# A change to a kernel

A Trainium2 kernel in raw Bass. Each change is traced through the code before it is run; then its result is given, and at the end why.

## The kernel

This version passes the check below. Parts that the changes do not touch are left out, as marked.

~~~python
from contextlib import ExitStack
import numpy as np
import concourse.bass as bass
from concourse import mybir
F32 = mybir.dt.float32
BF16 = mybir.dt.bfloat16
I32 = mybir.dt.int32
U8 = mybir.dt.uint8
ALU = mybir.AluOpType
ACT = mybir.ActivationFunctionType
AX = mybir.AxisListType
P = 128
D = 128
B = 4
S = 256
QT = S // P
S2 = 512
CT = S2 // P
EPS = 1e-5
MASKED = -1e30
STRIP = 32
class Steps:
    def __init__(self, sem, names, begun=0):
        self.sem, self.names, self.turn, self.begun = sem, list(names), 0, begun
        self.place = {n: begun + k + 1 for k, n in enumerate(self.names)}
        assert len(self.place) == len(self.names)
    def end(self, name):
        assert self.names[self.turn % len(self.names)] == name, (self.names[self.turn % len(self.names)], name)
        self.turn += 1
        return self.sem, 1
    def done(self, name, turn=0):
        return self.sem, turn * len(self.names) + self.place[name]
    def passed(self, turn):
        return self.sem, turn * len(self.names) + self.begun
# ... lines 35 to 37 left out
    of = chip.lasting.get(name)
    chip.lasting[name] = Steps(of.sem, names, of.begun + of.turn) if of else Steps(chip.stay.enter_context(chip.nc.semaphore(name)), names)
    return chip.lasting[name]
def fp(handle):
    return handle[tuple(slice(None) for _ in handle.shape)]
# ... lines 43 to 49 left out
        sb = lambda n, s: ctx.enter_context(nc.sbuf_tensor(f"{label}_{n}", s, F32))
# ... lines 51 to 53 left out
        self.rstd = sb("rstd", [P, QT])
def tail_dve(nc, eng, chip, t, dve, pool, turn, addend, residual, seq=None, of=""):
# ... lines 56 to 59 left out
        last = nc.vector.bn_stats(t.stats[:, q, :], t.y[:, q, :])
# ... lines 61 to 64 left out
        last = nc.vector.bn_aggr(t.mv[:, q, :], t.stats[:, q, :])
# ... lines 66 to 68 left out
        last = nc.vector.tensor_scalar(chip.x_tok[:, seq, q, :], t.y[:, q, :], t.mv[:, q, 0:1], t.rstd[:, q:q + 1],
                                       ALU.subtract, ALU.mult)
    last.then_inc(*dve.end("normed" + of))
def tail_pool(nc, eng, chip, t, dve, pool, turn, of=""):
    eng.wait_ge(*dve.done("var" + of, turn))
    nc.gpsimd.tensor_tensor(fp(t.rstd), t.mv[:, :, 1], chip.eps[:, 0:QT], ALU.add).then_inc(*pool.end("vareps" + of))
    eng.wait_ge(*pool.done("vareps" + of, turn))
    nc.gpsimd.tensor_tensor(fp(t.rstd), fp(t.rstd), chip.neghalf[:, 0:QT], ALU.pow).then_inc(*pool.end("rstd" + of))
# ... lines 77 to 82 left out
        self.sem, self.value = sem, 0
    def begin(self, by):
        self.before, self.by = self.value, by
# ... lines 86 to 96 left out
        self.count, self.names, self.turn = count, list(names), 0
        self.place = {n: k for k, n in enumerate(self.names)}
        assert len(self.place) == len(self.names)
    def end(self, name):
        assert self.names[self.turn] == name, (self.names[self.turn], name)
        self.turn += 1
        return self.count.one()
    def done(self, name):
        return self.count.of(self.place[name])
def counted(chip, name, by=1):
    if name not in chip.counts:
        chip.counts[name] = Count(chip.stay.enter_context(chip.nc.semaphore(name)))
# ... lines 109 to 114 left out
    def __init__(self, nc, chip, ctx, label, NH, NK, turn_at=None):
        sb = lambda n, s, dt=F32: ctx.enter_context(nc.sbuf_tensor(f"{label}_{n}", s, dt))
# ... lines 117 to 120 left out
        self.last = self.U - 1
# ... lines 122 to 126 left out
        self.shift = sb("shift", [2 * STRIPS, 2, S])
# ... lines 128 to 133 left out
        self.turned, self.shifted, self.shift_in = count("turned"), count("shifted"), count("shift_in", 16)
        self.scoredT, self.exped = count("scoredT"), count("exped")
        self.summed, self.copied = count("summed"), count("copied")
        self.headed, self.inverted, self.attended = count("headed"), count("inverted"), count("attended")
# ... lines 138 to 171 left out
        for at in range(0, P, STRIP):
            eng.dma_start(h.q[at:at + h.hd, :, b, :], q1[at:at + STRIP, i, n * S:(n + 1) * S]).then_inc(*h.heads_in[b].landed())
        for at in range(0, P, STRIP):
            eng.dma_start(h.k[at:at + h.hd, :, b, :], k1[at:at + STRIP, i, n * h.NK:(n + 1) * h.NK]).then_inc(*h.heads_in[b].landed())
def strips_shift(sp, h, between=None):
# ... lines 177 to 194 left out
        last = nc.scalar.activation(keys, fp(chip.ones).unsqueeze(1).to_broadcast([P, h.G, 512]), ACT.Copy)
    last.then_inc(*h.padded_k.one())
def strips_pe(nc, eng, chip, h, vhead, v_ready, mask=None, early=None, late=None):
    ps = chip.ps
# ... lines 199 to 224 left out
        s, bank = s0 + i, h.bank(b, g, u, i)
# ... lines 226 to 264 left out
    def heads(b, m):
        eng.wait_ge(*h.copied.of(b * h.G + 2 * m + 1))
        for g in range(2):
            for qt in range(QT):
                at = qt * S + g * P
                last = nc.tensor.transpose(ps[:, MISC, at:at + P], h.oT[:, b % 2, 2 * m + g, qt * P:(qt + 1) * P], chip.ident[:, :])
        last.then_inc(*h.headed.one())
# ... lines 272 to 300 left out
def strips_act(nc, eng, chip, h, attT=None):
    ps = chip.ps
# ... lines 303 to 324 left out
def strips_dve(nc, eng, chip, h, c, heads_of, addend, late=None):
    ps = chip.ps
# ... lines 327 to 343 left out
    def heads(b, m):
        eng.wait_ge(*h.headed.of(b * h.GP + m))
        o = ps[:, MISC, :].rearrange("p (t h c) -> p t h c", t=QT, c=STRIP)
        nc.vector.reciprocal(fp(h.rec), o[:, :, :, 8]).then_inc(*h.inverted.one())
        eng.wait_ge(*h.inverted.of(b * h.GP + m))
        nc.vector.tensor_tensor(heads_of(b)[:, :, 8 * m:8 * m + 8, :], o[:, :, :, 0:8],
                                fp(h.rec).unsqueeze(3).to_broadcast([P, QT, 8, 8]), ALU.mult).then_inc(*h.attended.one())
# ... lines 351 to 393 left out
        h.added, self.stats, self.var = count("added"), count("stats"), count("var")
        self.raised, self.rstd, self.normed = count("raised"), count("rstd"), count("normed")
# ... lines 396 to 402 left out
        last = nc.tensor.transpose(chip.ps[:, MISC, qt * P:(qt + 1) * P], att[:, qt, :], chip.ident[:, :])
# ... lines 404 to 408 left out
        last = nc.tensor.matmul(out, attT[:, b % 2, qt * P:(qt + 1) * P], wo, start=True, stop=bo is None)
# ... lines 410 to 414 left out
        last = nc.tensor.transpose(chip.ps[:, bank, x * P:(x + 1) * P], chip.x_tok[:, PAIR * i + x // QT, x % QT, :], chip.ident[:, :])
# ... lines 416 to 486 left out
def l0_attn(nc, chip):
    with ExitStack() as ctx:
        sb = lambda n, s, dt=F32: ctx.enter_context(nc.sbuf_tensor(f"l0a_{n}", s, dt))
# ... lines 490 to 492 left out
        N = PAIR * S
        xT, latent, low = sb("xT", [P, B // PAIR, N]), sb("latent", [P, B // PAIR, N]), sb("low", [32, B // PAIR, N])
        q1, k1 = sb("q1", [P, B // PAIR, N]), sb("k1", [P, B // PAIR, N])
        att, attT = sb("att", [P, 2, QT, 16, 8]), sb("attT", [P, 2, S])
        wq, wk = sb("wq", [32, D]), sb("wk", [P, D])
        rows = sb("rows", [1, 2, D])
        cols, low_col, bv = sb("cols", [P, 3]), sb("low_col", [32, 1]), sb("bv", [P, 16, 8])
        ps, w = chip.ps, chip.w
# ... lines 501 to 556 left out
            nc.vector.tensor_copy(cols[:, 1:3], ps[:, 6, 1:3]).then_inc(*dve.end("cols"))
# ... lines 558 to 638 left out
        sb = lambda n, s, dt=F32: ctx.enter_context(nc.sbuf_tensor(f"l3x_{n}", s, dt))
# ... lines 640 to 642 left out
        q1, k1 = sb("q1", [P, B // PAIR, PAIR * S]), sb("k1", [P, B // PAIR, PAIR * S2])
        wq, wk = sb("wq", [P, D]), sb("wk", [P, D])
        att, attT = sb("att", [P, 2, QT, 16, 8]), sb("attT", [P, 2, S])
        ps, w = chip.ps, chip.w
# ... lines 647 to 714 left out
            nc.tensor.matmul(ps[:, 7, :], fp(wq), xT[:, 0, :], start=True, stop=True).then_inc(*pe.end("q0"))
# ... lines 716 to 723 left out
                    nc.tensor.matmul(ps[:, 5, :], fp(wq), xT[:, 1, :], start=True, stop=True).then_inc(*pe.end("q1"))
# ... lines 725 to 744 left out
        sb = lambda n, s, dt=F32: ctx.enter_context(nc.sbuf_tensor(f"l2a_{n}", s, dt))
# ... lines 746 to 750 left out
        q0, k0, q1, k1 = [sb(n, [P, B // PAIR, N]) for n in ("q0", "k0", "q1", "k1")]
        att = sb("att", [P, 2, QT, 16, 8])
        ps, w = chip.ps, chip.w
# ... lines 754 to 851 left out
def l1_attn(nc, chip):
    with ExitStack() as ctx:
        sb = lambda n, s, dt=F32: ctx.enter_context(nc.sbuf_tensor(f"l1a_{n}", s, dt))
# ... lines 855 to 857 left out
        N = PAIR * S
        xT = sb("xT", [P, B // PAIR, N])
        q1, k1 = sb("q1", [P, B // PAIR, N]), sb("k1", [P, B // PAIR, N])
        cosine, sine = sb("cosine", [P, 2, N]), sb("sine", [P, 2, N])
        weights = sb("weights", [P, 2, 2, D])
        lam, lam2, neglam = sb("lam", [P, 2, 4]), sb("lam2", [P, 2]), sb("neglam", [P, 1])
        gain = sb("gain", [P, 8])
        diff, sq = sb("diff", [P, QT, 16, 8]), sb("sq", [P, QT, 16, 8])
        ms, rms = sb("ms", [P, QT, 16]), sb("rms", [P, QT, 16])
        att, attT = sb("att", [P, 2, QT, 32, 8]), sb("attT", [P, 2, S])
        gained = sb("gained", [P, QT, 16, 8])
        ps, w = chip.ps, chip.w
# ... lines 870 to 876 left out
        diffs, squares, means, raised, roots, scaled, gains = [count(n) for n in ("diff", "sq", "ms", "raised", "roots", "scaled", "gained")]
# ... lines 878 to 1037 left out
def l3_attn(nc, chip):
    with ExitStack() as ctx:
        sb = lambda n, s: ctx.enter_context(nc.sbuf_tensor(f"l3a_{n}", s, F32))
        PAIRS, TILES = B // PAIR, PAIR * QT
        N = PAIR * S
# ... lines 1043 to 1046 left out
        stats, mv, rstd = sb("stats", [P, PAIRS, TILES, 6]), sb("mv", [P, PAIRS, TILES, 2]), sb("rstd", [P, PAIRS, TILES])
        ps, w = chip.ps, chip.w
        both = lambda *names: [f"{n}{i}" for i in range(PAIRS) for n in names]
# ... lines 1050 to 1055 left out
        bank = {"q0": 0, "q1": 1, "k0": 2, "k1": 3, "v0": 4, "v1": 5, "kv0": 6, "kv1": 7, "oT0": 0, "oT1": 1, "y0": 2, "y1": 3}
# ... lines 1057 to 1189 left out
        sb = lambda k, s: ctx.enter_context(nc.sbuf_tensor(f"{label}_{k}", s, F32))
# ... lines 1191 to 1225 left out
def l0_ffn(nc, chip):
    E, TILES, AHEAD = 8, B * QT, 3
# ... lines 1228 to 1591 left out
def l2_xattn(nc, chip):
    with ExitStack() as ctx:
# ... lines 1594 to 1600 left out
        part, mean, tilt = sb("part", [P, B]), sb("mean", [P, B]), sb("tilt", [P, 2, D])
# ... lines 1602 to 1635 left out
        def _(eng):
# ... lines 1637 to 1641 left out
            def weights(b):
# ... lines 1643 to 1657 left out
            def attended(b):
# ... lines 1659 to 1784 left out
        def _(eng):
# ... lines 1786 to 1825 left out
            def attended(b):
# ... lines 1827 to 1876 left out
def l0_xattn(nc, chip):
    H, DH, NK = 8, 64, S2 + S
    KT, PAIRS = NK // P, H // 2
    ITEMS, N = PAIRS * QT, B * PAIRS * QT
    with ExitStack() as ctx:
        sb = lambda n, s, dt=F32: ctx.enter_context(nc.sbuf_tensor(f"l0x_{n}", s, dt))
        sem = lambda n: ctx.enter_context(nc.semaphore(f"l0x_{n}"))
# ... lines 1884 to 1888 left out
        top, den, inv = sb("top", [P, 2, 2]), sb("den", [P, 2, 2]), sb("inv", [P, 2, 2])
        spread, attT = sb("spread", [P, 2, 2, DH]), sb("attT", [P, 2, PAIRS, S])
# ... lines 1891 to 1899 left out
        each = lambda name, n=N: [f"{name}{i}" for i in range(n)]
# ... lines 1901 to 1923 left out
        def _(eng):
# ... lines 1925 to 1931 left out
            def root(b, of, into, mv):
# ... lines 1933 to 1956 left out
        def _(eng):
# ... lines 1958 to 1975 left out
            def kept(name, b):
# ... lines 1977 to 1992 left out
            def maxima(n):
                eng.wait_ge(*pe_s.done(f"S{n}"))
                nc.vector.tensor_reduce(top[:, n % 2, :], flat(n).rearrange("p (j k) -> p j k", j=2), AX.X, ALU.max, negate=True).then_inc(*top_s.end(f"top{n}"))
            def inverses(n):
# ... lines 1997 to 2000 left out
            def attended(n):
                b, i = n // ITEMS, n % ITEMS
                eng.wait_ge(*pe_v.done(f"V{n}"))
                dst = attT[:, b % 2, i // QT, i % QT * P:(i % QT + 1) * P]
# ... lines 2005 to 2087 left out
        def _(eng):
            def values(name, b):
                eng.wait_ge(*pe_a.done(f"{name}_{b}"))
                nc.scalar.activation(v[:, b % 2, int(name[1]), :], ps[:, BANK(name, b), :], ACT.Copy).then_inc(*val_s.end(f"{name}_{b}"))
            def weights(n):
# ... lines 2093 to 2121 left out
        def _(eng):
# ... lines 2123 to 2183 left out
            def values(n):
# ... lines 2185 to 2230 left out
def l2_ffn(nc, chip):
    E, F, T, TILES = 8, 512, B * S, B * QT
    C = F // P
    with ExitStack() as ctx:
# ... lines 2235 to 2240 left out
        w1, w2 = sb("w1", [P, 2, F]), sb("w2", [P, 2, C, D])
# ... lines 2242 to 2244 left out
        nxt = [ctx.enter_context(nc.semaphore(f"l2f_{e}")) for e in ("gate_pe", "gate_dve", "main_pe", "main_dve", "main_act",
# ... lines 2246 to 2256 left out
        weights = nxt[6:8]
# ... lines 2258 to 2316 left out
        def _(eng):
# ... lines 2318 to 2334 left out
            with eng.Fori(0, E // 2) as i:
                for u in range(n + 2):
                    if u < n:
# ... lines 2338 to 2342 left out
                        cols = slice(half * 512, (half + 1) * 512)
# ... lines 2344 to 2359 left out
def l3_ffn(nc, chip):
    E, F, T, TILES = 7, 512, B * S, B * QT
    C = F // P
    CAPACITY = -(-5 * T * 2 // (4 * E))
    with ExitStack() as ctx:
# ... lines 2365 to 2372 left out
        picks, gates = sb("picks", [P, 2 * TILES, E]), sb("gates", [P, 2, TILES])
# ... lines 2374 to 2376 left out
        w1, w3, w2 = sb("w1", [P, 2, F]), sb("w3", [P, 2, F]), sb("w2", [P, 2, C, D])
# ... lines 2378 to 2380 left out
        sem = lambda n: ctx.enter_context(nc.semaphore(f"l3f_{n}"))
        weights = [sem("weights0"), sem("weights1")]
# ... lines 2383 to 2421 left out
        def _(eng):
            def mixed(r, u):
# ... lines 2424 to 2486 left out
            nc.vector.tensor_tensor(fp(keep), fp(keep), fp(picks), ALU.mult).then_inc(*cdve.end("kept"))
            eng.wait_ge(*cdve.done("kept"))
            eng.wait_ge(*rdve.done("gates"))
# ... lines 2490 to 2529 left out
        def _(eng):
# ... lines 2531 to 2540 left out
            def counts():
# ... lines 2542 to 2544 left out
                nc.tensor.matmul(ps[:, 5, S:S + 2 * TILES * E], chip.ones[:, 0:P], flat, start=True, stop=True).then_inc(*cpe.end("counts"))
# ... lines 2546 to 2550 left out
            def spread(x):
# ... lines 2552 to 2558 left out
                last.then_inc(*gpe.end(f"spread{x}"))
            def inner(r, u):
                c, half = units[u]
                cols = slice(half * 512, (half + 1) * 512)
                if u == 0:
                    eng.wait_ge(weights[r % 2], r // 2 * 48 + 48)
# ... lines 2565 to 2573 left out
            def outer(r, u):
                c, half = units[u]
                eng.wait_ge(*mdve.done(f"mid{r}_{u}"))
                nc.tensor.matmul(ps[:, 6 + half, :], w2[:, r % 2, c, :], mid[:, u % 2, :], start=False, stop=False).then_inc(*mpe.end(f"acc{r}_{u}"))
# ... lines 2578 to 2599 left out
FFN_LAYERS, FFN_HEADS, FFN_DH, FFN_IN = 6, 16, 64, 341
FFN_CHUNKS = [(0, P), (P, P), (2 * P, FFN_IN - 2 * P)]
EDGE = 32
SEEN = 2 * EDGE
WINDOWS = S // EDGE
def l1_ffn_constants():
# ... lines 2606 to 2615 left out
    inv = (f(1) / scale).astype(f)
    sign = np.where(np.arange(FFN_DH) < FFN_DH // 2, f(-1), f(1))[None, :]
    cos, sin = np.cos(freqs).astype(f), (np.sin(freqs) * sign).astype(f)
    tab = np.stack([np.stack([cos * scale * f(8), sin * scale * f(8)]), np.stack([cos * inv, sin * inv])]).astype(f)
# ... lines 2620 to 2635 left out
def l1_ffn_enter(nc, chip, f):
    with ExitStack() as ctx:
# ... lines 2638 to 2649 left out
        def _(sp):
            n = 0
            for dst, src in [(raw[:, 0, :], a["L1_ffn_ln_g"]), (raw[:, 1, :], a["L1_ffn_ln_b"]), (raw[:, 2, :], a["L1_ffn_b2"]),
                             (fp(raw_b1), a["L1_ffn_b1"]), (fp(f.xpos), a["c_xpos"]),
                             (fp(raw_band), a["c_band"])]:
                sp.dma_start(dst, src).then_inc(loads, 16)
# ... lines 2656 to 2662 left out
        def _(eng):
# ... lines 2664 to 2670 left out
            last.then_inc(*pe.end("cols"))
        @block.vector
        def _(eng):
            nc.vector.memset(fp(f.mean_w), 1.0 / D)
            nc.vector.memset(fp(f.cols), 0.0).then_inc(*dve.end("clear"))
            for b in range(B):
                eng.wait_ge(*pe.done(f"x{b}"))
                nc.vector.tensor_copy(f.xr[:, b, :], ps[:, b, 0:S]).then_inc(*dve.end(f"x{b}"))
            eng.wait_ge(*pe.done("cols"))
# ... lines 2680 to 2710 left out
class Unit:
# ... lines 2712 to 2716 left out
    def past(self, n):
        return Unit(self.j, self.k - n)
def after(eng, steps, name, unit):
    if unit.real:
        eng.wait_ge(*steps.done(name, unit.t))
HALF_HEADS = ((0, 0), (1, 0), (0, 1), (1, 1))
PROJ = [(k, hh, q) for k, hh in HALF_HEADS for q in range(QT)]
QK, ITEMS = 4 * QT, FFN_HEADS // 2
# ... lines 2725 to 2737 stand in the diff
        sb = lambda n, s, dt=F32: ctx.enter_context(nc.sbuf_tensor(f"l1fb_{n}", s, dt))
# ... lines 2739 to 2745 stand in the diff
        w.qT, w.kT = sb("qT", [P, 2, ITEMS, S]), sb("kT", [P, 2, ITEMS, EDGE + S])
        w.v = sb("v", [P, 2, WINDOWS, ITEMS, DH + 1])
        w.shift, w.rden = sb("shift", [P, ITEMS, 2, QT]), sb("rden", [P, 2, 2, QT])
        w.p, w.att = sb("p", [P, 2, QT, 2, SEEN]), sb("att", [P, 2, QT, 2, DH])
        w.both = sb("both", [P, 2 * ITEMS, 2, S])
        w.x1s, w.diff = sb("x1s", [P, S]), sb("diff", [P, S])
        w.g, w.rstd = sb("g", [P, 3, S]), sb("rstd", [P, QT])
        w.dsq = w.g[:, 2, :].rearrange("p (q n) -> p q n", q=QT)
        sem = lambda n: ctx.enter_context(nc.semaphore(f"l1fb_{n}"))
        w.ready, w.tables = sem("ready"), sem("tables")
# ... lines 2756 to 2772 stand in the diff
        def _(sp):
            def scores_weights(l, n):
                k, hh = HALF_HEADS[n]
                at = k * H * DH + hh * 512
                if l:
                    sp.wait_ge(*w.proj.done(f"p{2 * n + 1}", B * l - 1))
                sp.dma_start(w.wqkv[:, at:at + 512], a["L1_ffn_Wqkv"][l, :, at:at + 512]).then_inc(w.qk_in[n], 16)
            def value_weights(l):
                if l:
                    sp.wait_ge(*w.proj.done("p11", B * l - 1))
# ... lines 2783 to 2793 stand in the diff
                sp.dma_start(w.w2[:, 0:2, :], a["L1_ffn_W2"][l, 0:2 * P, :].rearrange("(c p) d -> p c d", p=P)).then_inc(w.w2_in, 16)
                sp.dma_start(w.w2[0:FFN_IN - 2 * P, 2, :], a["L1_ffn_W2"][l, 2 * P:FFN_IN, :]).then_inc(w.w2_in, 16)
            def even_windows(t):
                sp.wait_ge(*w.vals.done("v11", t))
# ... lines 2798 to 2833 left out
def l1_ffn_run(eng, plan, lead, step):
    def body(u):
        for name in plan:
            kind = name.rstrip("0123456789'")
            unit = u.past(name.count("'") - lead.get(kind, 0))
            if unit.real or name in LAST_OUT and unit.past(1).real:
                number = name[len(kind):].rstrip("'")
                step[kind](unit, *([int(number)] if number else []))
    units, rounds = B * FFN_LAYERS, FFN_LAYERS - 1
    for k in range(-2, 2):
        body(Unit(None, k))
    with eng.Fori(0, rounds) as j:
        for k in range(2, 2 + B):
            body(Unit(j, k))
# ... lines 2848 to 2865 stand in the diff
        after(eng, w.norm, "vareps", x)
        nc.gpsimd.tensor_tensor(fp(w.rstd), fp(w.rstd), chip.neghalf[:, 0:QT], ALU.pow).then_inc(*w.root.end("root"))
    l1_ffn_run(eng, POOL_PLAN, {"n": PROJECT, "root": FEED}, {"n": unit_norm, "root": root})
def l1_ffn_dve(nc, eng, chip, f, w):
    DH = FFN_DH
# ... lines 2871 to 2885 stand in the diff
        after(eng, w.rot, "rot7", x.past(1))
        for k in range(2):
            for part, (lo, hi) in ((0, (0, DH)), (1, (DH // 2, DH)), (1, (0, DH // 2))):
                o = slice(0, DH) if part == 0 else slice(DH // 2 - lo, DH - lo)
                last = nc.vector.tensor_tensor(w.turn_tab[:, k, part, :, o], f.xpos[:, k, part, :, o],
                                               f.spread[:, k, x.layer, lo:hi].unsqueeze(1).to_broadcast([P, QT, hi - lo]), ALU.mult)
        last.then_inc(w.tables, 1)
        eng.wait_ge(w.tables, x.layer + 1)
# ... lines 2894 to 2899 stand in the diff
        tab = lambda part, o: w.turn_tab[:, k, part, q, o].unsqueeze(1).to_broadcast([P, 8, o.stop - o.start])
        nc.vector.tensor_tensor(r1, src, tab(0, slice(0, DH)), ALU.mult)
        for lo in (0, DH // 2):
# ... lines 2903 to 2911 stand in the diff
        nc.vector.tensor_reduce(w.shift[:, c, :, :], ps[:, SCORE_BANK:SCORE_BANK + 2, 0:QT * SEEN].rearrange("p j (q n) -> p j q n", n=SEEN),
                                AX.X, ALU.max, negate=True).then_inc(*w.max.end(f"max{c}"))
    def inverses(x, c):
# ... lines 2915 to 2962 stand in the diff
    DH, ps = FFN_DH, chip.ps
    eng.wait_ge(w.ready, 2)
    def square(x, u):
        after(eng, w.proj, f"p{u}", x)
        after(eng, w.rot, f"ssq{(u - 2) % QK}", x.past(0 if u >= 2 else 1))
        nc.scalar.activation(w.sq[:, u % 2, :], ps[:, PROJ_BANK(u), :], ACT.Square).then_inc(*w.sqs.end(f"sq{u}"))
    def turned(x, n):
        to_k, pair, _ = TURNS[n]
        after(eng, w.turn, f"t{n}", x)
        dst = w.kT[:, x.odd, pair:pair + 2, EDGE:EDGE + S] if to_k else w.qT[:, x.odd, pair:pair + 2, :]
        nc.scalar.activation(dst, ps[:, TURN_BANK, :].rearrange("p (h t) -> p h t", t=S), ACT.Copy).then_inc(*w.turned.end(f"e{n}"))
    def values(x, u):
# ... lines 2975 to 2977 left out
        nc.scalar.activation(w.v[:, x.odd, 2 * (u - QK) + 1, :, 0:DH], ps[:, TURN_BANK, :].rearrange("p (h d) -> p h d", d=DH), ACT.Copy)\
            .then_inc(*w.vals.end(f"v{u}"))
    def weights(x, c):
        after(eng, w.max, f"max{c}", x)
        after(eng, w.T, f"T{(c - 2) % ITEMS}", x.past(0 if c >= 2 else 1))
        for j in range(2):
            for q in range(QT):
                last = nc.scalar.activation(w.p[:, c % 2, q, j, :], ps[:, SCORE_BANK + j, q * SEEN:(q + 1) * SEEN], ACT.Exp, bias=w.shift[:, c, j, q:q + 1])
        last.then_inc(*w.X.end(f"X{c}"))
# ... lines 2987 to 3003 stand in the diff
    def projected(x, u):
        k, hh, q = PROJ[u]
        if q == 0:
# ... lines 3007 to 3016 stand in the diff
    def odd_window(x, u):
# ... lines 3018 to 3029 stand in the diff
                                    weights[:, j, :, :], start=True, stop=True, tile_position=(0, DH * j))
        last.then_inc(*w.proj.end(f"p{u}"))
# ... lines 3032 to 3039 stand in the diff
            after(eng, w.turned, f"e{n - 1}", x)
        for c in range(2):
            for q in range(QT):
                at = (n % 2 * 2 + c) * P
                last = nc.tensor.transpose(ps[:, TURN_BANK, c * S + q * P:c * S + (q + 1) * P],
                                           w.qk[:, even + q, at:at + P], chip.ident[:, :])
        last.then_inc(*w.turn.end(f"t{n}"))
    def values_ready(x, c):
        after(eng, w.kept, f"c{c}", x)
# ... lines 3049 to 3058 stand in the diff
        after(eng, w.X, f"X{(c - 1) % ITEMS}", x.past(0 if c else 1))
        for j in range(2):
            nc.tensor.matmul(ps[:, SCORE_BANK + j, 0:QT * SEEN], chip.ident_b[:, :], fp(f.band).rearrange("p q t -> p (q t)"), start=True, stop=False)
# ... lines 3062 to 3069 left out
    def values(x, c):
        for n in range(WINDOWS):
            q, at = n // 4, EDGE * (n % 4)
            for j in range(2):
                rows = slice(DH * j, DH * j + DH)
                last = nc.tensor.matmul(ps[at:at + EDGE, VALUE_BANK + j, q * (DH + 1):(q + 1) * (DH + 1)],
                                        w.both[rows, ITEMS * x.odd + c, 0, EDGE * n:EDGE * (n + 1)],
# ... lines 3077 to 3144 stand in the diff
                "T": weights_turned, "y": lambda x, n: attended(x) if n == 1 else out(x), "mean": mean, "var": variance, "spread": spread,
                "gate": gates, "value": chunk_values})
def constants():
    f = np.float32
# ... lines 3149 to 3155 left out
    heads = (np.arange(P)[:, None] // 8 == np.arange(16)[None, :]).astype(f)
# ... lines 3157 to 3160 left out
    before = (np.arange(P)[:, None] < np.arange(P)[None, :]).astype(f)
    return {"c_ident": np.eye(P, dtype=f), "c_rope": np.ascontiguousarray(rope), "c_heads": heads,
            "c_band": band, "c_sel8": sel8, "c_before": before, "c_rank": np.tile(np.arange(8, 0, -1, dtype=f), (P, 1)),
            **l1_ffn_constants()}
LAYER_1 = ("l1_attn", "l1_xattn")
def program(nc, a, out, stages):
    with ExitStack() as ctx:
# ... lines 3168 to 3225 left out
        with ExitStack() as stay:
            for name, n in TURNED.items():
                raw = stay.enter_context(nc.sbuf_tensor(f"raw_{name}", [P, n, D], F32))
                src = {"L0_ffn_We": "e o i -> o e i"}.get(name)
# ... lines 3230 to 3270 left out
~~~

## The check

Each version is built for the chip and then run in the instruction-level simulator with its race detector on. The run must end, and the outputs must be finite and agree with the reference within bounds. A version can fail by a data race, a semaphore race, a deadlock, NaN or inf, wrong values, a read of memory that it has not written, or a refusal by the build. The simulator fills memory that was never written with NaN and refuses most reads of bytes that still belong to an earlier tile. The race detector takes semaphore waits and drains, with what follows from them, as order. Queue order serves between TensorE's matmuls and transposes, except in the row-tile case below; on another engine it does not order a compute instruction's write after an earlier compute instruction's read, whatever the distance. It also counts as data races, when nothing orders them, two engines on one PSUM bank and 32-partition quadrant, reads included; two matmuls from different row tiles of one tiling mode into one bank and quadrant; and two Pool instructions in which different Q7 cores both read or both write the same 16 partitions, the cores being counted from each operand's start partition. A wait on an engine's compute instruction covers its earlier compute instructions. Most reads of SBUF or PSUM bytes last written under another tensor's name are refused, padding included.

## Change 1, to the kernel above

~~~diff
--- before.py
+++ after.py
@@ -2725,13 +2725,19 @@
 TURNS = [(n // 2 % 2, n // 4 * 4 + n % 2 * 2, n // 2 * 2) for n in range(8)]
 SCORE_BANK, VALUE_BANK, ITEM_BANK, TURN_BANK = 0, 2, 4, 5
 PROJ_BANK = lambda u: 6 + u % 2
-PE_PLAN = """G6' B0 V6' S0 t4' gate01' T7' gate2'    G7' B1 V7' S1 t5' T0 p0 value01' p1    G0 B2 V0 S2 t6' T1 p2 y2' p8    G1 B3 V1 S3 t7' T2 p3 y1 p9
-             G2 B4 V2 S4 t0 T3 p4 mean p10       G3 B5 V3 S5 t1 T4 p5 var p11          G4 B6 V4 S6 t2 T5 p6          G5 B7 V5 S7 t3 T6 p7 spread""".split()
-DVE_PLAN = """inv6' att6' max0 r7' tab    inv7' att7' max1 g2' r0 g0' g1'    inv0 att0 max2 r1 x2'    inv1 att1 max3 r2 x1
-              inv2 att2 max4 r3 centre    inv3 att3 max5 r4 vareps           inv4 att4 max6 r5 diag xs    inv5 att5 max7 r6 xn""".split()
-ACT_PLAN = """e4' X0 c7' gelu0' gelu1' gelu2'    e5' X1 c0 q0 q1    e6' X2 c1 q2 v8    e7' X3 c2 q3 v9
-              e0 X4 c3 q4 v10    e1 X5 c4 q5 v11    e2 X6 c5 q6    e3 X7 c6 q7""".split()
-POOL_PLAN = """n6'    n7'    n0    n1    n2    n3 root    n4    n5""".split()
+FED = {"y1": (3, 1), "mean": (3, 1), "var": (2, 1), "spread": (2, 1), "gate0": (4, 0), "gate1": (5, 0), "gate2": (5, 1),
+       "value0": (2, 1), "value1": (3, 1), "value2": (2, 1), "y2": (2, 1)}
+BEHIND = 2
+PE_PLAN = """B0 S0 T7' G6' t4' V6' p0 t5' spread'    B1 S1 T0 G7' p1 V7' gate'    B2 S2 G0 p2 V0 T1 t6' p8 value0'    B3 S3 T2 G1 t7' V1 p3 p9 value2'
+             B4 S4 T3 G2 t0 V2 p4 y1    B5 S5 T4 G3 t1 V3 p5 y2' mean    B6 S6 T5 G4 t2 V4 p6 p10 var    B7 S7 T6 G5 t3 V5 p7 p11""".split()
+DVE_PLAN = """max0 inv6' att6' r7' tab    xn' max1 inv7' att7' r0    max2 inv0 att0 r1    g0' g1' max3 inv1 att1 r2
+              g2' max4 inv2 att2 r3    x1 max5 inv3 att3 r4    x2' centre max6 inv4 att4 r5    vareps max7 inv5 att5 r6 diag""".split()
+ACT_PLAN = """X0 e4' c7' q0 e5'    X1 c0 q1 gelu0' gelu1' gelu2'    X2 c1 q2 e6' v8    X3 c2 e7' q3 v9
+              X4 c3 e0 q4    X5 shift c4 e1 q5    X6 dsq c5 e2 q6 v10    X7 c6 e3 q7 v11 xs""".split()
+POOL_PLAN = """n7'    n0    n1    n2    n3    n4    n5    root n6""".split()
+def fed(chip, name, n=P):
+    bank, half = FED[name]
+    return chip.ps[0:n, bank, half * S:(half + 1) * S]
 def l1_ffn_layers(nc, chip, f):
     H, DH, L = FFN_HEADS, FFN_DH, FFN_LAYERS
     with ExitStack() as ctx:
@@ -2739,7 +2745,7 @@
         w = FfnWork()
         w.wqkv, w.wo = sb("wqkv", [P, 3 * H * DH]), sb("wo", [P, ITEMS, D])
         w.w1, w.w2 = sb("w1", [P, 2 * FFN_IN]), sb("w2", [P, 3, D])
-        w.turn_tab, w.col, w.tiny = sb("turn_tab", [P, 2, 2, QT, DH]), sb("col", [P, 9]), sb("tiny", [P, 8])
+        w.turn_tab, w.col = sb("turn_tab", [P, 2, 2, QT, DH]), sb("col", [P, 9])
         w.xs = sb("xs", [P, 2, S])
         w.sq, w.ssq, w.rinv = sb("sq", [P, 2, 512]), sb("ssq", [P, 8, 8]), sb("rinv", [P, 8, 8])
         w.qk, w.r2 = sb("qk", [P, QK, 512]), sb("r2", [P, 2, 512])
@@ -2756,17 +2762,18 @@
         w.qk_in, w.v_in, w.dup_in = [sem(f"qk_in{n}") for n in range(4)], sem("v_in"), sem("dup_in")
         w.wo_in, w.w1_in, w.w2_in = sem("wo_in"), sem("w1_in"), sem("w2_in")
         each = lambda name, n: [f"{name}{i}" for i in range(n)]
-        w.proj, w.turn = Steps(sem("proj"), [f"p{u}" for u in (0, 1, 2, 8, 3, 9, 4, 10, 5, 11, 6, 7)]), Steps(sem("turn"), each("t", 8))
+        w.proj, w.turn = Steps(sem("proj"), [f"p{u}" for u in (0, 1, 2, 8, 3, 9, 4, 5, 6, 10, 7, 11)]), Steps(sem("turn"), each("t", 8))
         w.S, w.T, w.V = lasting(chip, "scores", each("S", ITEMS)), lasting(chip, "turned", each("T", ITEMS)), lasting(chip, "values", each("V", ITEMS))
-        w.feed = Steps(sem("feed"), ["y1", "mean", "var", "spread", "gate01", "gate2", "value01", "y2"])
+        w.mixed, w.feed = Steps(sem("mixed"), ["y1", "mean", "var"]), Steps(sem("feed"), ["spread", "gate", "value0", "value2", "y2"])
         w.xsteps = Steps(sem("xsteps"), ["xs"])
-        w.rot = Steps(sem("rot"), [f"{s}{u}" for u in range(QK) for s in ("rot", "ssq", "clamp")])
+        w.rot = Steps(sem("rot"), [f"{s}{u}" for u in range(QK) for s in ("ssq", "clamp", "rot")])
         w.max, w.inv = lasting(chip, "maxima", each("max", ITEMS)), lasting(chip, "inverses", each("inv", ITEMS))
         w.att_made = lasting(chip, "attended", each("att", ITEMS))
-        w.norm = Steps(sem("norm"), ["x1", "x1s", "diff", "dsq", "vareps", "diag", "xn0", "xn", "g2", "g0", "g1", "x2"])
+        w.norm, w.moved = Steps(sem("norm"), ["x1", "diff", "vareps", "diag"]), Steps(sem("moved"), ["x1s", "dsq"])
+        w.made = Steps(sem("made"), ["xn0", "xn", "g0", "g1", "g2", "x2"])
         w.sqs, w.turned, w.vals = Steps(sem("sqs"), each("sq", QK)), Steps(sem("turned"), each("e", 8)), Steps(sem("vals"), [f"v{u}" for u in range(8, 12)])
         w.X, w.kept, w.gelu = lasting(chip, "weights", each("X", ITEMS)), lasting(chip, "weights_kept", each("c", ITEMS)), Steps(sem("gelu"), each("gelu", 3))
-        w.unit_norm, w.root = Steps(sem("unit_norm"), [f"{s}{u}" for u in range(QK) for s in ("add", "rinv", "qk")]), Steps(sem("root"), ["root"])
+        w.unit_norm, w.root = Steps(sem("unit_norm"), [f"{s}{u}" for u in range(QK) for s in ("rinv", "add", "qk")]), Steps(sem("root"), ["root"])
         a = chip.a
         block = ctx.enter_context(nc.Block())
         @block.sync
@@ -2783,11 +2790,11 @@
                 sp.dma_start(w.wqkv[:, 2 * H * DH:3 * H * DH], a["L1_ffn_Wqkv"][l, :, 2 * H * DH:3 * H * DH]).then_inc(w.v_in, 16)
             def out_weights(l):
                 if l:
-                    sp.wait_ge(*w.feed.done("y1", B * l - 1))
+                    sp.wait_ge(*w.mixed.done("y1", B * l - 1))
                 sp.dma_start(fp(w.wo), a["L1_ffn_Wo"][l, :, :].rearrange("(c p) d -> p c d", p=P)).then_inc(w.wo_in, 16)
             def feed_weights(l):
                 if l:
-                    sp.wait_ge(*w.feed.done("value01", B * l - 1))
+                    sp.wait_ge(*w.feed.done("value2", B * l - 1))
                 sp.dma_start(fp(w.w1), a["L1_ffn_W1"][l, :, :]).then_inc(w.w1_in, 16)
                 if l:
                     sp.wait_ge(*w.feed.done("y2", B * l - 1))
@@ -2848,18 +2855,18 @@
     for k in range(2 + B * rounds, units + 2):
         body(Unit(None, k))
 PROJECT, FEED = 1, -1
-LAST_OUT = ("T0", "c0")
+LAST_OUT = ("T0", "T1", "c0", "c1")
 def l1_ffn_pool(nc, eng, chip, f, w):
     heads = lambda r: r.rearrange("p (h d) -> p h d", d=FFN_DH)
     nc.gpsimd.memset(w.kT[:, :, :, 0:EDGE], 0.0)
     nc.gpsimd.memset(w.v[:, :, 0, :, :], 0.0)
     nc.gpsimd.memset(w.v[:, :, 1:WINDOWS:2, :, FFN_DH:FFN_DH + 1], 1.0).then_inc(w.ready, 1)
     def unit_norm(x, u):
+        after(eng, w.rot, f"clamp{u}", x)
+        nc.gpsimd.tensor_tensor(w.rinv[:, u, :], w.ssq[:, u, :], chip.neghalf[:, 0:8], ALU.pow).then_inc(*w.unit_norm.end(f"rinv{u}"))
         after(eng, w.rot, f"rot{u}", x)
         nc.gpsimd.tensor_tensor(w.qk[:, u, :], w.qk[:, u, :], w.r2[:, u % 2, :], ALU.add).then_inc(*w.unit_norm.end(f"add{u}"))
-        after(eng, w.rot, f"clamp{u}", x)
-        nc.gpsimd.tensor_tensor(w.rinv[:, u, :], w.ssq[:, u, :], chip.neghalf[:, 0:8], ALU.pow).then_inc(*w.unit_norm.end(f"rinv{u}"))
-        after(eng, w.unit_norm, f"rinv{u}", x)
+        after(eng, w.unit_norm, f"add{u}", x)
         nc.gpsimd.tensor_tensor(heads(w.qk[:, u, :]), heads(w.qk[:, u, :]),
                                 w.rinv[:, u, :].unsqueeze(2).to_broadcast([P, 8, FFN_DH]), ALU.mult).then_inc(*w.unit_norm.end(f"qk{u}"))
     def root(x):
@@ -2871,15 +2878,8 @@
     ps = chip.ps
     heads = lambda r: r.rearrange("p (h d) -> p h d", d=DH)
     nc.vector.memset(w.xs[DH:P, :, 0:1], 0.0)
-    nc.vector.memset(fp(w.tiny), 1e-24)
     nc.vector.memset(w.x1s[DH:P, 0:1], 0.0).then_inc(w.ready, 1)
     eng.wait_ge(w.ready, 2)
-    def shifted(x):
-        xr, xs = f.xr[:, x.b, :], w.xs[:, x.odd, :]
-        after(eng, w.norm, "x2", x.past(B))
-        after(eng, w.proj, "p7", x.past(2))
-        nc.vector.tensor_copy(xs[0:DH, :], xr[0:DH, :])
-        nc.vector.tensor_copy(xs[DH:P, 1:S], xr[DH:P, 0:S - 1]).then_inc(*w.xsteps.end("xs"))
     def tables(x):
         if x.b:
             return
@@ -2894,6 +2894,9 @@
     def rotate(x, u):
         k, hh, q = PROJ[u]
         after(eng, w.sqs, f"sq{u}", x)
+        nc.vector.tensor_reduce(w.ssq[:, u, :], heads(w.sq[:, u % 2, :]), AX.X, ALU.add).then_inc(*w.rot.end(f"ssq{u}"))
+        after(eng, w.rot, f"ssq{u}", x)
+        nc.vector.tensor_scalar(w.ssq[:, u, :], w.ssq[:, u, :], 1e-24, None, ALU.max).then_inc(*w.rot.end(f"clamp{u}"))
         after(eng, w.turn, f"t{u // 2 * 2 + 1}", x.past(1))
         after(eng, w.unit_norm, f"add{(u - 2) % QK}", x.past(0 if u >= 2 else 1))
         src, r1, r2 = heads(ps[:, PROJ_BANK(u), :]), heads(w.qk[:, u, :]), heads(w.r2[:, u % 2, :])
@@ -2903,9 +2906,6 @@
             o, other = slice(lo, lo + DH // 2), slice(DH // 2 - lo, DH - lo)
             last = nc.vector.tensor_tensor(r2[:, :, o], src[:, :, other], tab(1, o), ALU.mult)
         last.then_inc(*w.rot.end(f"rot{u}"))
-        nc.vector.tensor_reduce(w.ssq[:, u, :], heads(w.sq[:, u % 2, :]), AX.X, ALU.add).then_inc(*w.rot.end(f"ssq{u}"))
-        after(eng, w.rot, f"ssq{u}", x)
-        nc.vector.tensor_tensor(w.ssq[:, u, :], w.ssq[:, u, :], fp(w.tiny), ALU.max).then_inc(*w.rot.end(f"clamp{u}"))
     by_head = lambda: ps[:, VALUE_BANK:VALUE_BANK + 2, 0:QT * (DH + 1)].rearrange("p j (q d) -> p j q d", q=QT)
     def maxima(x, c):
         after(eng, w.S, f"S{c}", x)
@@ -2915,48 +2915,43 @@
         after(eng, w.V, f"V{c}", x)
         nc.vector.reciprocal(w.rden[:, c % 2, :, :], by_head()[:, :, :, DH]).then_inc(*w.inv.end(f"inv{c}"))
     def attended(x, c):
-        after(eng, w.T, f"T{(c - 1) % ITEMS}", x.past(0 if c else 1))
+        after(eng, w.T, f"T{c}", x)
         after(eng, w.inv, f"inv{c}", x)
         nc.vector.tensor_tensor(w.att[:, c % 2, :, :, :].rearrange("p q j d -> p j q d"), by_head()[:, :, :, 0:DH],
                                 w.rden[:, c % 2, :, :].unsqueeze(3).to_broadcast([P, 2, QT, DH]), ALU.mult).then_inc(*w.att_made.end(f"att{c}"))
     def residual(x):
-        after(eng, w.norm, "x2", x.past(1))
-        if x.b == 0:
-            nc.vector.tensor_copy(fp(w.col), f.cols[:, :, x.layer])
-        after(eng, w.feed, "y1", x)
-        nc.vector.tensor_tensor(f.xr[:, x.b, :], ps[:, VALUE_BANK, 0:S], f.xr[:, x.b, :], ALU.add).then_inc(*w.norm.end("x1"))
-        after(eng, w.norm, "x1", x)
-        nc.vector.tensor_copy(w.x1s[0:DH, :], f.xr[0:DH, x.b, :])
-        nc.vector.tensor_copy(w.x1s[DH:P, 1:S], f.xr[DH:P, x.b, 0:S - 1]).then_inc(*w.norm.end("x1s"))
+        after(eng, w.mixed, "y1", x)
+        nc.vector.tensor_tensor(f.xr[:, x.b, :], fed(chip, "y1"), f.xr[:, x.b, :], ALU.add).then_inc(*w.norm.end("x1"))
     def centred(x):
-        after(eng, w.feed, "mean", x)
-        nc.vector.tensor_tensor(fp(w.diff), fp(w.x1s), ps[:, VALUE_BANK, 0:S], ALU.subtract).then_inc(*w.norm.end("diff"))
-        after(eng, w.norm, "diff", x)
-        nc.vector.tensor_tensor(w.g[:, 2, :], fp(w.diff), fp(w.diff), ALU.mult).then_inc(*w.norm.end("dsq"))
+        after(eng, w.mixed, "mean", x)
+        nc.vector.tensor_tensor(fp(w.diff), fp(w.x1s), fed(chip, "mean"), ALU.subtract).then_inc(*w.norm.end("diff"))
     def variance(x):
-        after(eng, w.feed, "var", x)
-        nc.vector.tensor_scalar(fp(w.rstd), ps[:, VALUE_BANK, 0:QT], EPS, None, ALU.add).then_inc(*w.norm.end("vareps"))
+        after(eng, w.mixed, "var", x)
+        nc.vector.tensor_scalar(fp(w.rstd), fed(chip, "var")[:, 0:QT], EPS, None, ALU.add).then_inc(*w.norm.end("vareps"))
     def diagonals(x):
         after(eng, w.root, "root", x)
         nc.vector.tensor_tensor(w.dsq, chip.ident[:, :].unsqueeze(1).to_broadcast([P, QT, P]),
                                 w.rstd[:, :].unsqueeze(2).to_broadcast([P, QT, P]), ALU.mult).then_inc(*w.norm.end("diag"))
     def normed(x):
+        after(eng, w.made, "x2", x.past(1))
+        if x.b == 0:
+            nc.vector.tensor_copy(fp(w.col), f.cols[:, :, x.layer])
         after(eng, w.feed, "spread", x)
-        nc.vector.tensor_tensor(fp(w.diff), fp(w.diff), ps[:, VALUE_BANK, 0:S], ALU.mult).then_inc(*w.norm.end("xn0"))
-        after(eng, w.norm, "xn0", x)
-        nc.vector.tensor_scalar(fp(w.diff), fp(w.diff), w.col[:, 0:1], w.col[:, 1:2], ALU.mult, ALU.add).then_inc(*w.norm.end("xn"))
+        nc.vector.tensor_tensor(fp(w.diff), fp(w.diff), fed(chip, "spread"), ALU.mult).then_inc(*w.made.end("xn0"))
+        after(eng, w.made, "xn0", x)
+        nc.vector.tensor_scalar(fp(w.diff), fp(w.diff), w.col[:, 0:1], w.col[:, 1:2], ALU.mult, ALU.add).then_inc(*w.made.end("xn"))
     def gated(x, i):
         n = FFN_CHUNKS[i][1]
-        after(eng, w.feed, "gate2" if i == 2 else "value01", x)
+        after(eng, w.feed, "value2" if i == 2 else "value0", x)
         after(eng, w.gelu, f"gelu{i}", x)
-        src = ps[0:n, 7, S:2 * S] if i == 2 else ps[0:n, VALUE_BANK + i, 0:S]
-        nc.vector.scalar_tensor_tensor(w.g[0:n, i, :], src, w.col[0:n, 3 + i:4 + i], w.g[0:n, i, :], ALU.add, ALU.mult).then_inc(*w.norm.end(f"g{i}"))
+        nc.vector.scalar_tensor_tensor(w.g[0:n, i, :], fed(chip, f"value{i}", n), w.col[0:n, 3 + i:4 + i], w.g[0:n, i, :], ALU.add, ALU.mult)\
+            .then_inc(*w.made.end(f"g{i}"))
     def out(x):
         after(eng, w.feed, "y2", x)
-        nc.vector.scalar_tensor_tensor(f.xr[:, x.b, :], ps[:, VALUE_BANK, 0:S], w.col[:, 2:3], f.xr[:, x.b, :], ALU.add, ALU.add).then_inc(*w.norm.end("x2"))
+        nc.vector.scalar_tensor_tensor(f.xr[:, x.b, :], fed(chip, "y2"), w.col[:, 2:3], f.xr[:, x.b, :], ALU.add, ALU.add).then_inc(*w.made.end("x2"))
     l1_ffn_run(eng, DVE_PLAN,
-               {"xs": 2, "tab": PROJECT, "r": PROJECT, "x": FEED, "centre": FEED, "vareps": FEED, "diag": FEED, "xn": FEED, "g": FEED},
-               {"xs": shifted, "tab": tables, "r": rotate, "max": maxima, "inv": inverses, "att": attended,
+               {"tab": PROJECT, "r": PROJECT, "x": FEED, "centre": FEED, "vareps": FEED, "diag": FEED, "xn": FEED, "g": FEED},
+               {"tab": tables, "r": rotate, "max": maxima, "inv": inverses, "att": attended,
                 "x": lambda x, n: residual(x) if n == 1 else out(x), "centre": centred, "vareps": variance, "diag": diagonals,
                 "xn": normed, "g": gated})
 def l1_ffn_act(nc, eng, chip, f, w):
@@ -2987,17 +2982,30 @@
     def kept(x, c):
         eng.wait_ge(*w.T.done(f"T{c}", x.t))
         if c == 0:
-            after(eng, w.feed, "y1", x.past(2))
-        parts = slice(0 if x.real else 1, 2 if c or x.past(1).real else 1)
+            after(eng, w.mixed, "y1", x.past(2))
+        parts = slice(0 if x.real else 1, 2 if c >= BEHIND or x.past(1).real else 1)
         nc.scalar.activation(w.both[:, ITEMS * x.odd + c, parts, :], ps[:, ITEM_BANK, :].rearrange("p (k t) -> p k t", k=2)[:, parts, :], ACT.Copy)\
             .then_inc(*w.kept.end(f"c{c}"))
     def gelu(x, i):
         n = FFN_CHUNKS[i][1]
-        after(eng, w.feed, "gate2" if i == 2 else "gate01", x)
-        src = ps[0:n, 7, 0:S] if i == 2 else ps[0:n, 6, i * S:(i + 1) * S]
-        nc.scalar.activation(w.g[0:n, i, :], src, ACT.Gelu, bias=w.col[0:n, 6 + i:7 + i]).then_inc(*w.gelu.end(f"gelu{i}"))
-    l1_ffn_run(eng, ACT_PLAN, {"q": PROJECT, "e": PROJECT, "v": PROJECT, "gelu": FEED},
-               {"q": square, "e": turned, "v": values, "X": weights, "c": kept, "gelu": gelu})
+        after(eng, w.feed, "gate", x)
+        nc.scalar.activation(w.g[0:n, i, :], fed(chip, f"gate{i}", n), ACT.Gelu, bias=w.col[0:n, 6 + i:7 + i]).then_inc(*w.gelu.end(f"gelu{i}"))
+    def moved_on(dst, src):
+        nc.scalar.activation(dst[0:DH, :], src[0:DH, :], ACT.Copy)
+        return nc.scalar.activation(dst[DH:P, 1:S], src[DH:P, 0:S - 1], ACT.Copy)
+    def next_input(x):
+        after(eng, w.made, "x2", x.past(B))
+        after(eng, w.proj, "p11", x.past(2))
+        moved_on(w.xs[:, x.odd, :], f.xr[:, x.b, :]).then_inc(*w.xsteps.end("xs"))
+    def residual_moved(x):
+        after(eng, w.norm, "x1", x)
+        moved_on(fp(w.x1s), f.xr[:, x.b, :]).then_inc(*w.moved.end("x1s"))
+    def squares(x):
+        after(eng, w.norm, "diff", x)
+        after(eng, w.feed, "y2", x.past(1))
+        nc.scalar.activation(w.g[:, 2, :], fp(w.diff), ACT.Square).then_inc(*w.moved.end("dsq"))
+    l1_ffn_run(eng, ACT_PLAN, {"q": PROJECT, "e": PROJECT, "v": PROJECT, "xs": 2, "shift": FEED, "dsq": FEED, "gelu": FEED},
+               {"q": square, "e": turned, "v": values, "X": weights, "c": kept, "gelu": gelu, "xs": next_input, "shift": residual_moved, "dsq": squares})
 def l1_ffn_pe(nc, eng, chip, f, w):
     H, DH, ps = FFN_HEADS, FFN_DH, chip.ps
     eng.wait_ge(w.ready, 2)
@@ -3007,10 +3015,7 @@
             eng.wait_ge(w.qk_in[u // 2], x.layer * 16 + 16)
         if u == 0:
             after(eng, w.xsteps, "xs", x)
-        if u < 2 and x.past(3).real:
-            after(eng, *((w.gelu, "gelu1"), (w.norm, "g2"))[u], x.past(3))
-        else:
-            after(eng, w.rot, f"rot{(u - 2) % QK}", x.past(0 if u >= 2 else 1))
+        after(eng, w.rot, f"rot{(u - 2) % QK}", x.past(0 if u >= 2 else 1))
         col = k * H * DH + hh * 512
         nc.tensor.matmul(ps[:, PROJ_BANK(u), :], w.xs[:, x.odd, q * P:(q + 1) * P], w.wqkv[:, col:col + 512], start=True, stop=True)\
             .then_inc(*w.proj.end(f"p{u}"))
@@ -3018,12 +3023,12 @@
         m = u - QK
         if m == 0:
             eng.wait_ge(w.v_in, x.layer * 16 + 16)
-        if m < 2 and x.past(1).real:
+        if m < 2:
             after(eng, w.turned, f"e{6 + m}", x.past(1))
-        elif m == 1:
-            after(eng, w.vals, "v8", x)
-        elif m >= 2:
-            after(eng, w.turned, f"e{m - 2}", x)
+            if m and not x.past(1).real:
+                after(eng, w.vals, "v8", x)
+        else:
+            after(eng, w.turned, f"e{m}", x)
         weights = w.wqkv[:, 2 * H * DH:3 * H * DH].rearrange("p (c j d) -> p j c d", j=2, d=DH)
         for j in range(2):
             last = nc.tensor.matmul(ps[DH * j:DH * j + DH, TURN_BANK, :].rearrange("p (c d) -> p c d", d=DH), w.xs[:, x.odd, SEEN * m:SEEN * m + SEEN],
@@ -3032,8 +3037,12 @@
     def turn(x, n):
         _, pair, even = TURNS[n]
         after(eng, w.unit_norm, f"qk{even + 1}", x)
-        if n < 3:
-            after(eng, w.vals, f"v{n + 9}", x)
+        before = {0: "v9", 3: "v10", 4: "v11"}
+        if n in before:
+            after(eng, w.vals, before[n], x)
+        elif n == 6:
+            after(eng, w.turned, "e5", x)
+            after(eng, w.gelu, "gelu2", x.past(2))
         elif n == 7 and x.past(-1).real:
             after(eng, w.vals, "v8", x.past(-1))
         else:
@@ -3049,10 +3058,17 @@
         if c == 0:
             eng.wait_ge(w.dup_in, x.t * 64 + 64)
         after(eng, w.att_made, f"att{(c - 1) % ITEMS}", x.past(0 if c else 1))
-        if c in (0, 1):
-            after(eng, w.norm, ("g1", "x2")[c], x.past(2))
-        elif c in (2, 3, 4, 6):
-            after(eng, w.norm, {2: "x1", 3: "diff", 4: "vareps", 6: "xn0"}[c], x.past(1))
+        if c == 7:
+            after(eng, w.made, "xn0", x.past(1))
+        if c in (1, 2):
+            after(eng, w.made, f"g{c}", x.past(2))
+        if c == 3:
+            after(eng, w.norm, "x1", x.past(1))
+        if c == 4:
+            after(eng, w.norm, "diff", x.past(1))
+            after(eng, w.made, "x2", x.past(2))
+        if c == 5:
+            after(eng, w.norm, "vareps", x.past(1))
     def band(x, c):
         if c % 2 == 0:
             after(eng, w.turned, f"e{c // 4 * 4 + 2 + c // 2 % 2}", x)
@@ -3077,68 +3093,72 @@
                                         w.v[rows, x.odd, n, c, :], start=True, stop=True, tile_position=(DH * j, at))
         last.then_inc(*w.V.end(f"V{c}"))
     def weights_turned(x, c):
-        before = x if c else x.past(1)
+        before = x if c >= BEHIND else x.past(1)
         if x.real:
             after(eng, w.X, f"X{c}", x)
-        after(eng, w.att_made, f"att{(c - 1) % ITEMS}", before)
-        after(eng, w.kept, f"c{(c - 1) % ITEMS}", before)
-        of = ([(0, w.p[:, c % 2, :, :, :])] if x.real else []) + ([(1, w.att[:, (c - 1) % 2, :, :, :])] if before.real else [])
+        after(eng, w.att_made, f"att{(c - BEHIND) % ITEMS}", before)
+        if c:
+            eng.wait_ge(*w.kept.done(f"c{c - 1}", x.t))
+        else:
+            after(eng, w.kept, f"c{ITEMS - 1}", x.past(1))
+        if c == 1:
+            after(eng, w.gelu, "gelu0", x.past(2))
+        of = ([(0, w.p[:, c % 2, :, :, :])] if x.real else []) + ([(1, w.att[:, c % 2, :, :, :])] if before.real else [])
         for k, tile in of:
             for q in range(QT):
                 at = k * S + q * P
                 last = nc.tensor.transpose(ps[:, ITEM_BANK, at:at + P], tile[:, q, :, :].rearrange("p j n -> p (j n)"), chip.ident[:, :])
         last.then_inc(*w.T.end(f"T{c}"))
     def attended(x):
-        eng.wait_ge(*w.kept.done("c0", x.past(-1).t))
+        now = x.past(-1)
+        eng.wait_ge(*w.kept.done(f"c{BEHIND - 1}", now.t))
         eng.wait_ge(w.wo_in, x.layer * 16 + 16)
-        after(eng, w.att_made, "att1", x.past(-1))
-        after(eng, w.norm, "x2", x.past(1))
+        after(eng, w.att_made, "att2", now)
         for c in range(ITEMS):
-            last = nc.tensor.matmul(ps[:, VALUE_BANK, 0:S], w.wo[:, c, :], w.both[:, (ITEMS * x.odd + c + 1) % (2 * ITEMS), 1, :],
+            last = nc.tensor.matmul(fed(chip, "y1"), w.wo[:, c, :], w.both[:, (ITEMS * x.odd + c + BEHIND) % (2 * ITEMS), 1, :],
                                     start=(c == 0), stop=(c == ITEMS - 1))
-        last.then_inc(*w.feed.end("y1"))
+        last.then_inc(*w.mixed.end("y1"))
     def mean(x):
-        after(eng, w.norm, "x1s", x)
-        after(eng, w.att_made, "att2", x.past(-1))
-        nc.tensor.matmul(ps[:, VALUE_BANK, 0:S], fp(f.mean_w), fp(w.x1s), start=True, stop=True).then_inc(*w.feed.end("mean"))
+        after(eng, w.moved, "x1s", x)
+        after(eng, w.att_made, "att3", x.past(-1))
+        nc.tensor.matmul(fed(chip, "mean"), fp(f.mean_w), fp(w.x1s), start=True, stop=True).then_inc(*w.mixed.end("mean"))
     def variance(x):
-        after(eng, w.norm, "dsq", x)
-        after(eng, w.att_made, "att3", x.past(-1))
+        after(eng, w.moved, "dsq", x)
+        after(eng, w.att_made, "att4", x.past(-1))
         for q in range(QT):
-            last = nc.tensor.matmul(ps[:, VALUE_BANK, q:q + 1], w.dsq[:, q, :], f.mean_w[:, 0:1], start=True, stop=True)
-        last.then_inc(*w.feed.end("var"))
+            last = nc.tensor.matmul(fed(chip, "var")[:, q:q + 1], w.dsq[:, q, :], f.mean_w[:, 0:1], start=True, stop=True)
+        last.then_inc(*w.mixed.end("var"))
     def spread(x):
         after(eng, w.norm, "diag", x)
-        after(eng, w.att_made, "att5", x.past(-1))
-        nc.tensor.matmul(ps[:, VALUE_BANK, 0:S], chip.ones[:, 0:P], w.g[:, 2, :], start=True, stop=True)\
-            .then_inc(*w.feed.end("spread"))
-    def gates(x, which):
-        if which == 1:
-            after(eng, w.norm, "xn", x)
-            eng.wait_ge(w.w1_in, x.layer * 16 + 16)
-            after(eng, w.rot, "rot6", x.past(-2))
-            for i in (0, 1):
-                at, n = FFN_CHUNKS[i]
-                last = nc.tensor.matmul(ps[0:n, 6, i * S:(i + 1) * S], w.w1[:, FFN_IN + at:FFN_IN + at + n], fp(w.diff), start=True, stop=True)
-            last.then_inc(*w.feed.end("gate01"))
-        else:
-            after(eng, w.rot, "rot7", x.past(-2))
-            at, n = FFN_CHUNKS[2]
-            for i, of in enumerate((FFN_IN, 0)):
-                last = nc.tensor.matmul(ps[0:n, 7, i * S:(i + 1) * S], w.w1[:, of + at:of + at + n], fp(w.diff), start=True, stop=True)
-            last.then_inc(*w.feed.end("gate2"))
+        after(eng, w.att_made, "att6", x.past(-1))
+        nc.tensor.matmul(fed(chip, "spread"), chip.ones[:, 0:P], w.g[:, 2, :], start=True, stop=True).then_inc(*w.feed.end("spread"))
+    def chunk(part, i):
+        at, n = FFN_CHUNKS[i]
+        of = FFN_IN if part == "gate" else 0
+        return nc.tensor.matmul(fed(chip, f"{part}{i}", n), w.w1[:, of + at:of + at + n], fp(w.diff), start=True, stop=True)
+    def gates(x):
+        now = x.past(-2)
+        after(eng, w.made, "xn", x)
+        eng.wait_ge(w.w1_in, x.layer * 16 + 16)
+        after(eng, w.turned, "e5", now)
+        chunk("gate", 1)
+        chunk("gate", 2)
+        if now.real or now.past(1).real:
+            eng.wait_ge(*w.kept.done("c0", now.t))
+        chunk("gate", 0).then_inc(*w.feed.end("gate"))
     def chunk_values(x, which):
-        after(eng, w.att_made, "att7", x.past(-1))
-        for i in (0, 1):
-            at, n = FFN_CHUNKS[i]
-            last = nc.tensor.matmul(ps[0:n, VALUE_BANK + i, 0:S], w.w1[:, at:at + n], fp(w.diff), start=True, stop=True)
-        last.then_inc(*w.feed.end("value01"))
+        now = x.past(-2)
+        after(eng, w.gelu, f"gelu{which or 1}", x)
+        after(eng, w.att_made, "att1" if which else "att0", now)
+        for i in ((0, 1), (), (2,))[which]:
+            last = chunk("value", i)
+        last.then_inc(*w.feed.end(f"value{which}"))
     def out(x):
-        after(eng, w.norm, "g1", x)
+        after(eng, w.made, "g2", x)
         eng.wait_ge(w.w2_in, x.layer * 32 + 32)
-        after(eng, w.att_made, "att0", x.past(-2))
+        after(eng, w.att_made, "att3", x.past(-2))
         for i, (at, n) in enumerate(FFN_CHUNKS):
-            last = nc.tensor.matmul(ps[:, VALUE_BANK, 0:S], w.w2[0:n, i, :], w.g[0:n, i, :], start=(i == 0), stop=(i == 2))
+            last = nc.tensor.matmul(fed(chip, "y2"), w.w2[0:n, i, :], w.g[0:n, i, :], start=(i == 0), stop=(i == 2))
         last.then_inc(*w.feed.end("y2"))
     l1_ffn_run(eng, PE_PLAN, {"p": PROJECT, "t": PROJECT, "y": FEED, "mean": FEED, "var": FEED, "spread": FEED, "gate": FEED, "value": FEED},
                {"p": lambda x, u: (projected if u < QK else odd_window)(x, u), "t": turn, "G": values_ready, "B": band, "V": values, "S": scores,
~~~

### Trace

1. Hunks in order.
- Plans: `FED` puts feed results in half 1 of banks 2 and 3 (`y1`, `mean`, `value1` in bank 3; `var`, `spread`, `value0`, `value2`, `y2` in bank 2), `gate0` in bank 4 half 0, `gate1`/`gate2` in bank 5. `BEHIND = 2`; four new plans.
- `tiny` is removed.
- Semaphores: `mixed`, `moved`, `made` are split off; `proj` and `rot` are reordered, `unit_norm` too.
- DMA waits follow the new names.
- `LAST_OUT` gains `T1`, `c1`. Pool runs rinv before add.
- DVE: ssq and clamp come first in `rotate`; the shifts and the square move to ACT; feed reads go through `fed`.
- ACT: new `next_input`, `residual_moved`, `squares`; `kept` uses `BEHIND`.
- PE: waits of `projected`, `odd_window`, `turn`, `values_ready`, `weights_turned` and all feed functions.

2. Builder assertions. A name's unit is `u.past(primes - lead)`, and FEED is -1, so `y1` belongs to u-1 and `value0'` to u-2. PE emits p0 p1 p2 p8 p3 p9 p4 p5 p6 p10 p7 p11, equal to the new `proj` list. `mixed` sees y1, mean, var. `feed` sees spread, gate, value0, value2, y2. `made` sees xn0, xn, g0, g1, g2, x2. `norm` sees x1, diff, vareps, diag. Turns run t4' to t7', then t0 to t3. Pool runs n7', n0 to n6. All match.

3. Pool swap. Could rinv of unit x+1 overwrite `w.rinv[:, u, :]` while the multiply of unit x still reads it? Pool waits on its own `add` of later items, and that wait covers the earlier multiply. Could the DVE reduce overwrite `ssq` before Pool has read it? For u=0, r7 of unit x waited for add5(x), which covers rinv0(x). For u=1, r0 waited for add6(x). For u≥2 an add at least as late was awaited. Closed. The clamp waits for `ssq{u}`, and its scalar form matches that of `variance`.

4. Item pipeline. T{c} transposes `w.att[:, c % 2]`, which holds item c-2, after waiting for `att{(c - BEHIND) % ITEMS}`. att{c} rewrites that slot after `after(eng, w.T, f"T{c}", x)`. `kept` stores item c-2 in slot c, and y1 reads `(ITEMS * x.odd + c + BEHIND) % 16` after kept c1 of the next unit. Correct.

5. Bank 5. Order: t5, e5, gate1/gate2 (waits `e5`), gelu2, t6 (waits e5 and `gelu2` of u-2), e6, p8, v8, t7 (waits v8), e7, p9, v9, t0 (waits v9). Later p10 waits e2, t3 waits v10, p11 waits e3 and t4 waits v11. In the drain `e5` is not real at k=24. There xn(22) goes back through spread, diag, root, var and dsq to ACT at k=23, after e7. Closed.

6. Bank 4. gate0 waits for kept c0 of u; T1 waits for `gelu0` of u-2. At k=25 kept c0 does not exist, but xn(23) depends through dsq(23) on ACT work after c1 of k=24. Closed.

7. Deadlock on a middle trip. DVE runs xn' before max1; xn needs spread', at the end of PE's chunk 0. gate' needs xn and c0, and ACT issues c0 before the gelus. T1 needs att7 and gelu0, both earlier. DVE's x1 needs y1, in PE chunk 4; `shift` needs x1, mean needs x1s, centre needs mean, and G4 comes later with `diff`. diag needs root, and Pool puts root before n6; r0 of the next body needs add6. No cycle.

8. ACT writers. `dsq` rewrites `g[:, 2, :]` after `y2` of the previous unit. xn0 rewrites `diff` after diag, hence after var and dsq. centre(u-1) follows x2(u-2) on DVE, whose wait on y2 covers PE's reads of `diff`. x1s is rewritten after the next x1, and DVE issues that after the earlier centre finished its chain. `xs` waits for `x2` four units back and `p11` two back. Closed.

9. Banks 2 and 3 on a middle trip (u real).
- spread waits att6; G7 waits xn0.
- value0 waits att0 of u; G1 waits `g1` of u-2.
- value2 waits att1 of u; G2 waits g2.
- y1 waits att2; G3 waits x1.
- y2 and mean wait att3; G4 waits diff and x2.
- var waits att4; G5 waits vareps.
Every DVE read is thus ordered before PE's next write. The order between value0's readers and value2's write rests on G1 alone: `chunk_values` itself waits only for `gelu{which or 1}` and an `att`.

10. Does that survive the drain? There are B * FFN_LAYERS = 24 units, and bodies run to k = 25. At k=24 unit 24 is not real, so by `if unit.real or name in LAST_OUT and unit.past(1).real` PE skips G1, V1, T2, t7', p3 and p9. PE still issues `value0'` for unit 22:
- chunk 0 goes to bank 2, columns 256:512, and chunk 1 to bank 3, columns 256:512.
The next PE entry is `value2'` for unit 22. Its waits:
- `after(eng, w.gelu, "gelu2", x)`: an ACT step, which needs only the gates.
- `after(eng, w.att_made, "att1", now)`: now is unit 24, not real, so `after` emits nothing.
Then `chunk("value", 2)` writes `fed(chip, "value2", n)`, bank 2, columns 256:512.

11. Who reads those bytes? DVE's `gated(x, 0)` reads `fed(chip, "value0", n)`, bank 2, columns 256:512, after value0 and gelu0. Does gelu2 imply g0? ACT's gelu waits for `gate` alone. Does any wait between the two PE entries name `made`? None remains. The write of value2 and the read by g0 are unordered, on the same bytes and the same bank and quadrants. The Trainium skill's PSUM page calls a TensorE write beside a VectorE read of one bank and quadrant a collision, whatever the address.

12. Other drain places. y1 of unit 23 at k=24 writes bank 3 while g1 of unit 22 may still read value1 there. Its waits are kept c1 of k=24, `wo_in` and an att2 that is not real; none covers g1. value0' at k=24 is safe, since T1 of k=24 waited for att7 of unit 23. y2 waits g2; var follows diff, issued after x2 on DVE. At k=25 value2 for unit 23 repeats step 10.

13. Weighing. The steady state closes, and the assertions and the wait graph hold. The missing order between g0's read and value2's write arises at k=24 and again at k=25, from waits absent on every schedule; y1 against g1 is second. If value2 landed early the numbers would be wrong too, but the detector should report the unordered pair first. The forecast is a data race in PSUM bank 2 during the drain.

Verdict before the run: it fails with a data race (chance of passing: 5 in 100).

### Result

The version failed with a data race.

~~~text
PsumBankConflict: PSUM bank conflict (core 0): DVE READ(ps) and the earlier PE WRITE(ps) both use PSUM bank 2, partitions 0-31, and nothing orders them: the earlier instruction is PE instruction #11861 and engine DVE is only synchronized with PE instructions through #11860.
Prior Instruction I-15450 :  PE Matmult wait:S[l1fb_gelu]>=69 out=[dt.float32@ps_set+1280:[[4096, 85], [1, 256]]] in=[dt.float32@l1fb_diff_set:[[256, 128], [1, 256]], dt.float32@l1fb_w1_set+256:[[682, 128], [1, 85]]] start_tensor_calc=True stop_tensor_calc=True tile_size=(128, 128) tile_position=(0, 0)  update:S[l1fb_feed]++1
Current Instruction I-9605 : DVE TensorScalarPtr wait:S[l1fb_gelu]>=67 out=[dt.float32@l1fb_g_set:[[768, 128], [1, 256]]] in=[dt.float32@ps_set+1280:[[4096, 128], [1, 256]], dt.float32@l1fb_col_set+3:[[9, 128], [1, 1]], dt.float32@l1fb_g_set:[[768, 128], [1, 256]]] op0=AluOpType.add reverse0=False op1=AluOpType.mult reverse1=False apply_transpose=False is_tensor_scalar_addr=False is_scalar_tensor_tensor=True is_tensor_tensor_scan=False negate_second_output=False  update:S[l1fb_made]++1
~~~

## Trying a fix

Steps 10 to 12 found it: PE #11861, waiting gelu>=69, is unit 22's `value2`, and I-9605 (gelu>=67) is DVE's `g0`, both at ps+1280. `value2` must wait for `g1`, which covers `g0` and also step 12's later `y1`.

~~~diff
--- before.py
+++ after.py
@@ -3151,4 +3151,6 @@
         after(eng, w.gelu, f"gelu{which or 1}", x)
         after(eng, w.att_made, "att1" if which else "att0", now)
+        if which:
+            after(eng, w.made, "g1", x)
         for i in ((0, 1), (), (2,))[which]:
             last = chunk("value", i)
~~~

The wait orders both DVE reads of `value0` and `value1` before `value2`, and by PE queue order before `y1` and `mean`, at k=24 and k=25 alike. On a middle trip DVE issues `g0'` and `g1'` before `att1`, already awaited, so no cycle arises; in the drain `g1` needs only `value0` and gelu1. The remaining risk is another order, missing in the drain or the next stage, that this race hid. Chance of passing: 87 in 100.

The patched version passed the check.

The pass confirms that the drain's missing order is supplied. The fault is cured for the check, and the patched version was not run on a chip. Only `g0` conflicts with `value2`; `g1` reads bank 3, so in the drain `value2` waits for one read more than it needs itself, and that wait serves `y1` at k=24. At k=25 `y1` and `mean` would belong to unit 24 and are not issued, so "k=24 and k=25 alike" holds for `value2` only. "`g1` needs only `value0` and gelu1" is loose: in DVE's queue it also follows `xn'` and `g0`.

## Why change 1 failed

The check and the Trainium skill's PSUM page require a TensorE write and a VectorE read of one bank and quadrant to be ordered. Before the change the third value chunk went to the second half of bank 7, away from `value0` in bank 2, and `y1` waited for the previous unit's `x2`. On a chip, the page reports `PSUM_COLLISION` and wrong data when accesses overlap; `value2` could also replace `value0` before `g0` reads it.

The trace in hindsight. The forecast was right. Steps 10 and 11 decided it: they reached unit 22, the body k=24, the bank and columns, and the pair value2 against g0. One sentence of step 9 is false: the order between value0's readers and value2's write does not rest on G1 alone. `DVE_PLAN` puts `g0' g1'` before `att1`, and a wait on att1 covers DVE's earlier instructions, so on a middle trip the `att1` wait in `chunk_values` orders g0 and g1 as well. The drain loses both waits, so the forecast stands. Step 12's second fault, `y1` of unit 23 against g1 of unit 22, is not in the message and was not run alone. The patched version closes it, since PE meets the new g1 wait in `value2'` before `y1`.

To carry over. When a buffer or a PSUM bank and quadrant is reused, whatever the columns in PSUM, and its reader is ordered before the next write only by a wait inside another pipeline step or by a wait on a later unit, check the drain bodies: see whether that step is still issued and whether each `after` on a unit past the end emits anything.
